# Four-level MetaFormer stack with layer norms, token mixers and top-two expert layers

A Trainium2 kernel in raw Bass, and a series of changes to it. Each change is traced through the code, then its result is given.

The kernel carries a [128, 512] fp32 activation, four images of 64 channels and 256 pixels, through four levels, each with its own token mixer and an eight-expert feed-forward layer. Every engine has its own program, and the named semaphores in `S` are what order one engine against another. In `norm` the tensor engine centres the data into `bank[4 + j]`, the scalar engine squares it, the tensor engine averages the squares into `bank[6 + j]`, the scalar engine forms `rstd` through `Ln` and `Exp`, and the vector engine multiplies. In `experts` the hidden matmuls alternate between `both[0]` (banks 0 and 1) and `both[1]` (banks 2 and 3), the scalar engine applies `Gelu`, and `down` projects into `bank[4 + e % 2]`. At levels 1 to 3 the vector and GPSIMD engines sum the routed expert terms.

## The inputs

The reference program's inputs, by name, type and shape:

~~~text
x: float32 [4, 64, 16, 16]
L0_conv_W: float32 [64, 64]
L0_conv_b: float32 [64]
L0_ffn_Wr: float32 [64, 8]
L0_ffn_br: float32 [8]
L0_ffn_W1: float32 [8, 64, 128]
L0_ffn_b1: float32 [8, 128]
L0_ffn_W2: float32 [8, 128, 64]
L0_ffn_b2: float32 [8, 64]
L0_ffn_gamma: float32 [64]
L0_ffn_beta: float32 [64]
L1_conv_w1: float32 [64, 64, 1, 1]
L1_conv_b1: float32 [64]
L1_conv_w3: float32 [64, 64, 3, 3]
L1_conv_b3: float32 [64]
L1_conv_w5: float32 [64, 64, 5, 5]
L1_conv_b5: float32 [64]
L1_conv_wq: float32 [32, 64, 1, 1]
L1_conv_bq: float32 [32]
L1_conv_wk: float32 [32, 64, 1, 1]
L1_conv_bk: float32 [32]
L1_conv_wv: float32 [64, 64, 1, 1]
L1_conv_bv: float32 [64]
L1_conv_sigma: float32 []
L1_conv_ca_w1: float32 [4, 64, 1, 1]
L1_conv_ca_w2: float32 [64, 4, 1, 1]
L1_conv_sa_w: float32 [1, 2, 7, 7]
L1_conv_tail_w: float32 [64, 128, 1, 1]
L1_conv_tail_b: float32 [64]
L1_ffn_Wg: float32 [64, 8]
L1_ffn_bg: float32 [8]
L1_ffn_W1: float32 [8, 64, 256]
L1_ffn_b1: float32 [8, 256]
L1_ffn_W2: float32 [8, 256, 64]
L1_ffn_b2: float32 [8, 64]
L2_conv_conv_w: float32 [64, 256]
L2_conv_gamma: float32 [64]
L2_conv_beta: float32 [64]
L2_ffn_gate_w: float32 [64, 8]
L2_ffn_gate_b: float32 [8]
L2_ffn_W1: float32 [8, 64, 128]
L2_ffn_b1: float32 [8, 128]
L2_ffn_W2: float32 [8, 128, 64]
L2_ffn_b2: float32 [8, 64]
L3_conv_Wk: float32 [64, 64]
L3_conv_bk: float32 [64]
L3_conv_Wq: float32 [64, 64]
L3_conv_bq: float32 [64]
L3_conv_Wv: float32 [64, 64]
L3_conv_bv: float32 [64]
L3_conv_Wr: float32 [64, 64]
L3_conv_br: float32 [64]
L3_conv_w_dw: float32 [64, 2]
L3_ffn_gate_w: float32 [64, 8]
L3_ffn_gate_b: float32 [8]
L3_ffn_W1: float32 [8, 64, 128]
L3_ffn_b1: float32 [8, 128]
L3_ffn_W2: float32 [8, 128, 64]
L3_ffn_b2: float32 [8, 64]
~~~

## The kernel

This version passes the check below. Parts that the changes do not touch are left out, as marked.

~~~python
import math
import numpy as np
import concourse.bass as bass
from concourse import mybir
from contextlib import ExitStack
BATCH, CH, SIDE = 4, 64, 16
PIX = SIDE * SIDE
HALVES, INNER = 2, BATCH // 2
PART = HALVES * CH
COLS = INNER * PIX
TILES = COLS // 128
EXPERTS, TOP_K = 8, 2
HIDDEN = [128, 256, 128, 128]
PAD_SIDE = SIDE + 4
TAPS = 25
LEVELS = 3
LN_EPS = [1e-6, 1e-5, 1e-5, 1e-6, 1e-5, 1e-6, 1e-5, 1e-6, 1e-5]
def pack_plan():
    plan = {
        "first": [("center", 128), ("average", 128), ("eps6", 1), ("eps5", 1), ("minus_one", 1), ("pad", 1)],
        "l0": [("identity", 128), ("W", 128), ("b_row", 64), ("router", 16), ("router_b", 8), ("e_b1", 8),
               ("e_b2", 8), ("gamma", 1), ("beta", 1), ("rank", 64)],
# ... lines 23 to 39 left out
def metaformer(nc, a):
    F32, F16, BF16 = mybir.dt.float32, mybir.dt.float16, mybir.dt.bfloat16
    ALU, ACT, AX = mybir.AluOpType, mybir.ActivationFunctionType, mybir.AxisListType.X
    mm, tr = nc.tensor.matmul, nc.tensor.transpose
    act = nc.scalar.activation
    V, G = nc.vector, nc.gpsimd
    SPANS, WIDTHS = pack_plan()
    with ExitStack() as ctx:
        def sb(name, shape, dt=F32):
            return ctx.enter_context(nc.sbuf_tensor(name, shape, dt))
        def sem(name):
            return ctx.enter_context(nc.semaphore(name))
        both = [ctx.enter_context(nc.psum_tensor(f"banks{2 * i}{2 * i + 1}", [128, 1024], F32)) for i in range(2)]
        bank = [both[i // 2][:, (i % 2) * 512:(i % 2 + 1) * 512] for i in range(4)]
        bank += [ctx.enter_context(nc.psum_tensor(f"bank{i}", [128, 512], F32)) for i in range(4, 8)]
# ... lines 55 to 73 left out
        rstd = sb("rstd", [PART, COLS])
        normed = 3 * [sb(f"normed{k}", [PART, COLS]) for k in range(3)]
        x = [x_in] + (3 * [sb(f"x{k}", [PART, COLS]) for k in range(3)])[:8]
        split_x = [sb(f"split_x{h}", [128, COLS], F16) for h in range(HALVES)]
        padded = [sb(f"padded{h}", [128, INNER * PAD_SIDE * PAD_SIDE], F16) for h in range(HALVES)]
        hidden = [sb(f"hidden{i}", [128, 2 * COLS]) for i in range(3)]
        last_wide = sb("last_wide", [PART, COLS])
        term_odd = sb("term_odd", [PART, COLS])
        total_odd = sb("total_odd", [PART, COLS])
        term = [sb(f"term{i}", [PART, COLS]) for i in range(2)]
        total = sb("total", [PART, COLS])
        def P(p, name):
            o, w = SPANS[p][name]
            return pack[p][:, o:o + w]
        def chunk(t, j):
            return t[:, j * PIX:(j + 1) * PIX]
        def tile(t, i):
            return t[:, i * 128:(i + 1) * 128]
        names = """act_chain ao_ps att_exp att_in att_ps attn bn_ab bn_out bn_ps bn_rstd bn_stats bn_var borders_zero c_tok
            ca_cl ca_e ca_h ca_in ca_r ca_s cbam_done conv_done conv_loaded conv_out conv_split ctx_ps
            ctx_sb dist dve_chain e_key e_lev field_bias final_ps first_loaded gated_c gauss_loaded haar
            k_ps l0_exp l0_exp_in l0_loaded l0_mixed l0_q l0_relu l0_rn l0_rs2 l0_sim l0_simsq l0_t
            l0_t_rows l0_term l0_x1b l0_xn l1_loaded l2_loaded l3_loaded lap_ps lap_sb ln_centered ln_out
            ln_rstd ln_squared ln_variance mix_ps mix_w moe_gelu moe_hidden moe_term moe_total moe_wide
            moe_y moe_y_sb neg_scale nonlocal_in out_stored pool_chain pool_setup q_exp q_in q_ps q_sb qc_ps
            qc_sb qk_done qk_lin qk_sb qk_sq route_exp route_logits route_logits0 route_parts route_rows
            route_shift route_transposed sa_bc sa_cl sa_exp sa_in sa_map sa_ps small_loaded split_hi
            split_lo tail toeplitz_loaded tok_a tok_d tok_ps usum_ready v3_ps v3_rows v_hi v_lo v_rows
            v_rows_ps vtok vtok_ps w0_ps x_loaded x_ready z_ps w1_loaded0 w1_loaded1 w1_loaded2 w1_loaded3
            w2_loaded0 w2_loaded1 w2_loaded2 w2_loaded3 w1_split0 w1_split1 w1_split2 w1_split3""".split()
        S = {n: sem(n) for n in names}
        block = ctx.enter_context(nc.Block())
        @block.sync
        def _(sp):
            sp.dma_start(x_in[:, :], a["x"]).then_inc(S["x_loaded"], 16)
            sp.dma_start(pack["l0"][:, :], a["pack_l0"]).then_inc(S["l0_loaded"], 16)
            sp.dma_start(stage[0][:, :], a["w1_0"]).then_inc(S["w1_loaded0"], 16)
            sp.dma_start(w2[0][:, :], a["w2_0"]).then_inc(S["w2_loaded0"], 16)
            sp.dma_start(conv5[:, :], a["conv5"]).then_inc(S["conv_loaded"], 16)
            sp.dma_start(conv3[:, :], a["conv3"]).then_inc(S["conv_loaded"], 16)
            sp.dma_start(conv1[:, :], a["conv1"]).then_inc(S["conv_loaded"], 16)
            sp.dma_start(stage[1][:, :], a["w1_1"]).then_inc(S["w1_loaded1"], 16)
            sp.dma_start(w2[1][:, :], a["w2_1"]).then_inc(S["w2_loaded1"], 16)
            sp.dma_start(toeplitz[:, :], a["toeplitz"]).then_inc(S["toeplitz_loaded"], 16)
            sp.dma_start(pack["l2"][:, :], a["pack_l2"]).then_inc(S["l2_loaded"], 16)
            sp.dma_start(gauss[:, :], a["gauss"]).then_inc(S["gauss_loaded"], 16)
            for l in (2, 3):
                sp.dma_start(stage[l][:, :], a[f"w1_{l}"]).then_inc(S[f"w1_loaded{l}"], 16)
                sp.dma_start(w2[l][:, :], a[f"w2_{l}"]).then_inc(S[f"w2_loaded{l}"], 16)
            sp.dma_start(pack["l3"][:, :], a["pack_l3"]).then_inc(S["l3_loaded"], 16)
            for j in range(INNER):
                sp.wait_ge(S["x_ready"], 2 * 8 + j + 1 - 2)
                sp.dma_start(a["out"][:, j * PIX:(j + 1) * PIX], chunk(x[8], j)).then_inc(S["out_stored"], 16)
            sp.wait_ge(S["out_stored"], 32)
# ... lines 128 to 149 left out
        R = [sb(f"R{h}", [96, COLS]) for h in range(2)]
        L = [sb(f"L{h}", [96, COLS]) for h in range(2)]
# ... lines 152 to 167 left out
        Z = sb("Z", [128, 8])
# ... lines 169 to 182 left out
        SETUP = 10
        NE = EXPERTS
        def grid(ap):
            return ap.rearrange("p (y x) -> p y x", x=SIDE)
        pads = [padded[h][:, :].rearrange("p (b y x) -> p b y x", b=INNER, y=PAD_SIDE) for h in range(2)]
        def spread_to(ap, n):
            g = ap.shape[1]
            return ap.unsqueeze(2).broadcast_to([ap.shape[0], g, n])
        def repeat(ap, n):
            return ap.unsqueeze(1).broadcast_to([ap.shape[0], n, ap.shape[1]])
        def g8(ap):
            return ap.rearrange("p (g e) -> p g e", e=8)
        class Steps:
            def __init__(self, eng, name):
                self.eng, self.sem, self.n = eng, S[name], 0
            def mark(self, ins):
                ins.then_inc(self.sem, 1)
                self.n += 1
                return self.n
            def link(self, ins):
                self.mark(ins)
                self.eng.wait_ge(self.sem, self.n)
        def x_count(k, j):
            return 2 * (k - 1) + j + 1
        fc_of = [h // 128 for h in HIDDEN]
        unit_base = [sum(NE * fc_of[i] for i in range(l)) for l in range(4)]
        LN_FFN = [1, 4, 6, 8]
        TRANSPOSE_AT = 4
        @block.tensor
        def _(pe):
            def norm(k, src, ready):
                for j in range(INNER):
                    ready(j)
                    mm(bank[4 + j][:, 0:PIX], P("first", "center"), chunk(src, j), start=True, stop=True)\
                        .then_inc(S["ln_centered"], 1)
                for j in range(INNER):
                    pe.wait_ge(S["ln_squared"], 2 * k + j + 1)
                    mm(bank[6 + j][:, 0:PIX], P("first", "average"), chunk(squares, j), start=True, stop=True)\
                        .then_inc(S["ln_variance"], 1)
            def x_ready(k):
                return lambda j: pe.wait_ge(S["x_ready"], x_count(k, j))
            def experts(l, k):
                fc, base = fc_of[l], unit_base[l]
                if l:
                    pe.wait_ge(S["ln_out"], 2 * k + 2)
                    pe.wait_ge(S[f"l{l}_loaded"], 16)
                    for i in range(TILES):
                        last = mm(bank[7][:, i * 16:(i + 1) * 16], tile(normed[k], i), P(f"l{l}", "router"),
                                  start=True, stop=True)
                    last.then_inc(S["route_logits"], 1)
                pe.wait_ge(S["split_lo"], 4 * (l + 1))
                pe.wait_ge(S["split_hi"], 4 * (l + 1))
                pe.wait_ge(S[f"w1_split{l}"], 2)
                pe.wait_ge(S[f"w2_loaded{l}"], 16)
                units = NE * fc
                def wide_at(e):
                    return max(TRANSPOSE_AT + 1 + e // 2, fc * (e - 1) + 1)
                def wide(e):
                    if e == 0:
                        pe.wait_ge(S["route_rows"], l)
                    if e >= 2:
                        pe.wait_ge(S["moe_term"], NE * (l - 1) + e - 1)
                    mm(bank[6 + e % 2][:, :], select[0:48, e * 128:(e + 1) * 128], rows[0:48, :],
                       start=True, stop=True).then_inc(S["moe_wide"], 1)
                def down(v):
                    e, f = divmod(v, fc)
                    pe.wait_ge(S["moe_gelu"], base + v + 1)
                    if f == 0 and e >= 2:
                        pe.wait_ge(S["moe_y_sb"], (NE - 1) * l + e - 1)
                    for h in range(HALVES):
                        last = mm(bank[4 + e % 2][64 * h:64 * h + 64, :],
                                  w2[l][:, (f * NE + e) * CH:(f * NE + e + 1) * CH],
                                  hidden[v % 3][:, h * 512:(h + 1) * 512], start=f == 0, stop=f == fc - 1)
                    last.then_inc(S["moe_y"], 1)
                for u in range(units):
                    e, f = divmod(u, fc)
                    if u >= 2:
                        pe.wait_ge(S["moe_gelu"], base + u - 1)
                    at = e * HIDDEN[l] + f * 128
                    for h in range(HALVES):
                        out = both[u % 2][:, h * 512:(h + 1) * 512]
                        mm(out, w1_hi[l][:, at:at + 128], split_x[h][:, :], start=True, stop=False)
                        last = mm(out, w1_lo[l][:, at:at + 128], split_x[h][:, :], start=False, stop=True)
                    last.then_inc(S["moe_hidden"], 1)
                    if u:
                        down(u - 1)
                    if l and u == TRANSPOSE_AT:
                        pe.wait_ge(S["route_parts"], l)
                        for i in range(TILES):
                            last = tr(bank[7][0:48, :].bitcast(BF16)[:, i * 128:(i + 1) * 128],
                                      parts[:, i * 48:(i + 1) * 48], ident16[:, :])
                        last.then_inc(S["route_transposed"], 1)
                    for e in range(NE if l else 0):
                        if wide_at(e) == u:
                            wide(e)
                for e in range(NE if l else 0):
                    if wide_at(e) >= units:
                        wide(e)
                down(units - 1)
            pe.wait_ge(S["first_loaded"], 16)
            norm(0, x[0], lambda j: pe.wait_ge(S["x_loaded"], 16))
            pe.wait_ge(S["l0_loaded"], 16)
            pe.wait_ge(S["ln_out"], 2)
            for i in range(TILES):
                last = mm(tile(bank[4], i), tile(normed[0], i), P("l0", "W"), start=True, stop=True)
            last.then_inc(S["l0_t"], 1)
            for j in range(INNER):
                pe.wait_ge(S["l0_xn"], j + 1)
                for h in range(HALVES):
                    for m in range(2):
                        at = j * PIX + m * 128
                        last = mm(bank[2 * j + h][:, m * PIX:(m + 1) * PIX], unit[64 * h:64 * h + 64, at:at + 128],
                                  chunk(unit, j)[64 * h:64 * h + 64, :], start=True, stop=True)
                    last.then_inc(S["l0_sim"], 1)
            pe.wait_ge(S["l0_t_rows"], 1)
            for j in range(INNER):
                pe.wait_ge(S["l0_simsq"], 2 * j + 2)
                for m in range(2):
                    for h in range(HALVES):
                        at = (2 * j + m) * 128 + 64 * h
                        last = mm(bank[5 + j][64 * h:64 * h + 64, 0:PIX], t_rows[:, at:at + 64],
                                  sq_sim[:, (2 * j + h) * 512 + m * PIX:(2 * j + h) * 512 + (m + 1) * PIX],
                                  start=m == 0, stop=m == 1)
                last.then_inc(S["l0_mixed"], 1)
            norm(1, x[1], x_ready(1))
            pe.wait_ge(S["usum_ready"], 2)
            for j in range(INNER):
                last = mm(bank[7][:, 16 * j:16 * j + 16], usum_wide[:, j * 128:(j + 1) * 128], P("l0", "router"),
                          start=True, stop=True)
            last.then_inc(S["route_logits0"], 1)
            experts(0, 1)
            norm(2, total, lambda j: pe.wait_ge(S["l0_term"], 16 + j + 1))
            norm(3, x[2], x_ready(2))
            pe.wait_ge(S["conv_split"], 2)
            pe.wait_ge(S["borders_zero"], 2)
            pe.wait_ge(S["v_hi"], 4)
            pe.wait_ge(S["v_lo"], 4)
            image = lambda ap: ap.rearrange("p (b y x) -> p b y x", b=INNER, x=SIDE)
            for t in range(TAPS):
                dy, dx = divmod(t, 5)
                for n, w in enumerate((conv_hi, conv_lo)):
                    for h in range(HALVES):
                        last = mm(image(bank[0][64 * h:64 * h + 64, :]), w[:, t * CH:(t + 1) * CH],
                                  pads[h][:, :, dy:dy + SIDE, dx:dx + SIDE],
                                  start=t == 0 and n == 0, stop=t == TAPS - 1 and n == 1)
            last.then_inc(S["conv_done"], 1)
            pe.wait_ge(S["l1_loaded"], 16)
            pe.wait_ge(S["conv_out"], 2)
            for h in range(HALVES):
                last = mm(bank[1][64 * h:64 * h + 64, :], P("l1", f"qk{h}"), O[:, :], start=True, stop=True)
            last.then_inc(S["qk_done"], 1)
            pe.wait_ge(S["ca_in"], 1)
            mm(bank[3][0:8, 0:4], P("l1", "ca1"), stats[:, :], start=True, stop=True).then_inc(S["ca_h"], 1)
            for i in range(TILES):
                last = mm(tile(bank[2], i), tile(O, i), P("l1", "wv"), start=True, stop=True)
            last.then_inc(S["v_rows_ps"], 1)
            pe.wait_ge(S["small_loaded"], 64)
            pe.wait_ge(S["ca_r"], 1)
            mm(bank[3][:, 0:2], ca2[0:8, :], ca_in[:, :], start=True, stop=True).then_inc(S["ca_s"], 1)
            def distances(j):
                for h in range(HALVES):
                    for m in range(2):
                        at = j * PIX + m * 128
                        last = mm(bank[4 + 2 * j + h][:, m * PIX:(m + 1) * PIX], L[h][0:96, at:at + 128],
                                  R[h][0:96, j * PIX:(j + 1) * PIX], start=True, stop=True)
                    last.then_inc(S["dist"], 1)
            pe.wait_ge(S["qk_lin"], 4)
            pe.wait_ge(S["qk_sq"], 4)
            pe.wait_ge(S["pool_setup"], SETUP)
            distances(0)
            pe.wait_ge(S["gated_c"], 2)
            for i in range(TILES):
                last = tr(tile(bank[3], i % 2 * 2 + i // 2), tile(gated, i), P("l0", "identity"))
            last.then_inc(S["c_tok"], 1)
            distances(1)
            pe.wait_ge(S["toeplitz_loaded"], 16)
            pe.wait_ge(S["v_rows"], 1)
            pe.wait_ge(S["sa_in"], 2)
            feats = sa_feat[:, :].rearrange("p (c b n h) -> p c n b h", c=2, b=INNER, n=2)
            for c in range(2):
                for n in range(2):
                    at = 8 * c + 4 * n
                    last = mm(bank[2][0:4, 0:PIX], sa_feat[:, at:at + 4], toeplitz[:, (2 * c + n) * PIX:(2 * c + n + 1) * PIX],
                              start=c + n == 0, stop=c + n == 2)
            last.then_inc(S["sa_ps"], 1)
            pe.wait_ge(S["qk_sb"], 1)
            for j in range(INNER):
                pe.wait_ge(S["attn"], 2 * j + 2)
                for r in range(4):
                    for m in range(2):
                        for h in range(HALVES):
                            i = 2 * j + h
                            at = i * 512 + m * PIX + r
                            last = mm(bank[j][64 * h:64 * h + 64, r * 65:(r + 1) * 65],
                                      attn[:, at:at + 4 * 63 + 1:4],
                                      v_rows[:, (2 * (2 * j + m) + h) * 65:(2 * (2 * j + m) + h + 1) * 65],
                                      start=m == 0, stop=m == 1)
                last.then_inc(S["ao_ps"], 1)
                if j == 0:
                    pe.wait_ge(S["sa_map"], 1)
                    for b in range(INNER):
                        last = mm(bank[3][:, b * PIX:(b + 1) * PIX], spread[0:4, b * 128:(b + 1) * 128],
                                  sa[:, 3 * PIX:4 * PIX], start=True, stop=True)
                    last.then_inc(S["sa_bc"], 1)
            pe.wait_ge(S["cbam_done"], 1)
            for j in range(INNER):
                mm(bank[2 + j][:, 0:PIX], P("l1", "tail0"), chunk(cbam, j), start=True, stop=False)
                pe.wait_ge(S["nonlocal_in"], j + 1)
                mm(bank[2 + j][:, 0:PIX], P("l1", "tail1"), chunk(nonlocal_, j), start=False, stop=True)\
                    .then_inc(S["tail"], 1)
            norm(4, x[3], x_ready(3))
            experts(1, 4)
            norm(5, x[4], x_ready(4))
            pe.wait_ge(S["l2_loaded"], 16)
            pe.wait_ge(S["ln_out"], 12)
            mm(bank[0][:, :], P("l2", "w0"), normed[5][:, :], start=True, stop=True).then_inc(S["w0_ps"], 1)
            pe.wait_ge(S["haar"], 3)
            for i in range(3):
                last = mm(bank[1][:, 0:128], P("l2", f"w{i + 1}"), detail[:, i * 128:(i + 1) * 128],
                          start=i == 0, stop=i == 2)
            last.then_inc(S["z_ps"], 1)
            pe.wait_ge(S["bn_stats"], 1)
            mm(bank[2][:, 0:2], P("l2", "pair_mean"), bn[:, 6:8], start=True, stop=True).then_inc(S["bn_ps"], 1)
            norm(6, x[5], x_ready(5))
            experts(2, 6)
            norm(7, x[6], x_ready(6))
            U = normed[7]
            pe.wait_ge(S["l3_loaded"], 16)
            pe.wait_ge(S["gauss_loaded"], 16)
            pe.wait_ge(S["ln_out"], 16)
            for i in range(TILES):
                last = tr(tile(bank[3], i), tile(U, i), P("l0", "identity"))
            last.then_inc(S["vtok_ps"], 1)
            mm(bank[0][:, :], P("l3", "wk"), U[:, :], start=True, stop=True).then_inc(S["k_ps"], 1)
            for i in range(TILES):
                last = mm(tile(bank[1], i), tile(U, i), P("l3", "wq"), start=True, stop=True)
            last.then_inc(S["q_ps"], 1)
            pe.wait_ge(S["vtok"], 1)
            for j in range(INNER):
                for n in range(2):
                    last = mm(bank[4 + j][:, :], tile(tok["v"], 2 * j + n), gauss[:, n * 512:(n + 1) * 512],
                              start=n == 0, stop=n == 1)
                last.then_inc(S["lap_ps"], 1)
            for i in range(TILES):
                last = mm(tile(bank[2], i), tile(U, i), P("l3", "wv"), start=True, stop=True)
            last.then_inc(S["v3_ps"], 1)
            def to_tokens(b, src, n):
                for i in range(TILES):
                    last = tr(tile(bank[b], i), tile(src, i), P("l0", "identity"))
                last.then_inc(S["tok_ps"], 1)
            pe.wait_ge(S["e_key"], 2)
            to_tokens(0, ekey, 1)
            pe.wait_ge(S["e_lev"], 2)
            to_tokens(6, elev[0], 2)
            pe.wait_ge(S["lap_sb"], 2)
            to_tokens(7, lap[0], 3)
            pe.wait_ge(S["v3_rows"], 1)
            to_tokens(2, lap[1], 4)
            pe.wait_ge(S["e_lev"], 6)
            to_tokens(3, elev[1], 5)
            to_tokens(4, elev[2], 6)
            pe.wait_ge(S["q_sb"], 1)
            for i in range(TILES):
                last = tr(tile(bank[1], i), tile(qtok[3], i), P("l0", "identity"))
            last.then_inc(S["qc_ps"], 1)
            pe.wait_ge(S["tok_a"], 2)
            for j in range(INNER):
                for n in range(2):
                    i = 2 * j + n
                    last = mm(bank[5][:, j * 128:(j + 1) * 128], tile(tok["value"], i), tile(tok["ek"], i),
                              start=n == 0, stop=n == 1)
            last.then_inc(S["ctx_ps"], 1)
            pe.wait_ge(S["tok_a"], 4)
            pe.wait_ge(S["tok_d"], 2)
            for j in range(INNER):
                for v, (en, ln) in enumerate((("e0", "v"), ("e1", "l1"), ("e2", "l2"))):
                    for n in range(2):
                        i = 2 * j + n
                        last = mm(bank[6 + j][:, v * 128:(v + 1) * 128], tile(tok[en], i), tile(tok[ln], i),
                                  start=n == 0, stop=n == 1)
                last.then_inc(S["att_ps"], 1)
            pe.wait_ge(S["ctx_sb"], 2)
            for j in range(INNER):
                last = mm(bank[0][:, j * 64:(j + 1) * 64], ctx_bd[:, j * 128:(j + 1) * 128], wr_scaled[:, :],
                          start=True, stop=True)
            last.then_inc(S["mix_ps"], 1)
            pe.wait_ge(S["qc_sb"], 1)
            for j in range(INNER):
                pe.wait_ge(S["mix_w"], 2 * j + 2)
                mm(bank[1 + j][:, 0:PIX], mix_bd[:, j * 128:(j + 1) * 128], chunk(query, j), start=True, stop=True)\
                    .then_inc(S["final_ps"], 1)
            norm(8, x[7], x_ready(7))
            experts(3, 8)
        @block.scalar
        def _(sc):
            sc.dma_start(pack["first"][:, :], a["pack_first"]).then_inc(S["first_loaded"], 16)
            nc.scalar.preload_act_table_set("natural_log_exp_and_others")
            st = Steps(sc, "act_chain")
            def norm(k):
                eps = P("first", "eps6" if LN_EPS[k] == 1e-6 else "eps5")
                for j in range(INNER):
                    sc.wait_ge(S["ln_centered"], 2 * k + j + 1)
                    act(chunk(squares, j), bank[4 + j][:, 0:PIX], ACT.Square).then_inc(S["ln_squared"], 1)
                marks = []
                for j in range(INNER):
                    sc.wait_ge(S["ln_variance"], 2 * k + j + 1)
                    marks.append(st.mark(act(chunk(log_var, j), bank[6 + j][:, 0:PIX], ACT.Ln, bias=eps)))
                for j in range(INNER):
                    sc.wait_ge(st.sem, marks[j])
                    act(chunk(rstd, j), chunk(log_var, j), ACT.Exp, scale=-0.5).then_inc(S["ln_rstd"], 1)
            def split(k, l):
                nc.scalar.preload_act_table_set("gelu_and_others")
                for j in range(INNER):
                    sc.wait_ge(S["ln_out"], 2 * k + j + 1)
                    for h in range(HALVES):
                        act(chunk(split_x[h], j)[64 * h:64 * h + 64, :], chunk(normed[k], j)[64 * h:64 * h + 64, :],
                            ACT.Copy).then_inc(S["split_hi"], 1)
            def tanh_half(out, in_):
                return act(out, in_, ACT.Tanh, scale=0.5)
            def experts(l, between):
                fc, base = fc_of[l], unit_base[l]
                for u in range(NE * fc):
                    e, f = divmod(u, fc)
                    sc.wait_ge(S["moe_hidden"], base + u + 1)
                    if u >= 3:
                        sc.wait_ge(S["moe_y"], base + u - 2)
                    act(hidden[u % 3][:, :], both[u % 2][:, :], ACT.Gelu,
                        bias=P(f"l{l}", "e_b1")[:, e * fc + f:e * fc + f + 1]).then_inc(S["moe_gelu"], 1)
                    between(u)
                    if u and u % fc == 0:
                        e = u // fc - 1
                        sc.wait_ge(S["moe_y"], base + u)
                        act(y_sb[e], bank[4 + e % 2][:, :], ACT.Identity, bias=P(f"l{l}", "e_b2")[:, e:e + 1])\
                            .then_inc(S["moe_y_sb"], 1)
                nc.scalar.preload_act_table_set("natural_log_exp_and_others")
            def route_exp(l):
                def step(u):
                    if u == 0:
                        sc.wait_ge(S["route_shift"], l)
                        tanh_half(rt["exp"][:, :], rt["shifted"][:, :]).then_inc(S["route_exp"], 1)
                return step
# ... lines 524 to 536 left out
            def image_routing(u):
                if u < 3:
                    sc.wait_ge(S["l0_exp_in"], u + 1)
                    a_in, a_out = (("shifted", "prob"), ("shifted2", "prob2"), ("shifted3", "exp3"))[u]
                    tanh_half(l0[a_out][:, :], l0[a_in][:, :]).then_inc(S["l0_exp"], 1)
# ... lines 542 to 599 left out
            for n, (b, name) in enumerate(((0, "ek"), (6, "e0"), (3, "e1"), (4, "e2"))):
                sc.wait_ge(S["tok_ps"], (1, 2, 5, 6)[n])
                act(tok[name][:, :], bank[b][:, :], ACT.Copy).then_inc(S["tok_a"], 1)
            sc.wait_ge(S["att_in"], 1)
            act(att[2][:, :], att[1][:, :], ACT.Exp).then_inc(S["att_exp"], 1)
            norm(8)
            split(8, 3)
            experts(3, route_exp(3))
        @block.vector
        def _(ve):
            st = Steps(ve, "dve_chain")
            TT, TS, STT = V.tensor_tensor, V.tensor_scalar, V.scalar_tensor_tensor
            def rmax(out, in_):
                return V.tensor_reduce(out, in_, AX, ALU.max)
            def rsum(out, in_):
                return V.tensor_reduce(out, in_, AX, ALU.add)
            def norm(k):
                for j in range(INNER):
                    ve.wait_ge(S["ln_rstd"], 2 * k + j + 1)
                    TT(chunk(normed[k], j), bank[4 + j][:, 0:PIX], chunk(rstd, j), ALU.mult).then_inc(S["ln_out"], 1)
            def split(k, l):
                for j in range(INNER):
                    for h in range(HALVES):
                        ve.wait_ge(S["split_hi"], 4 * l + 2 * j + h + 1)
                        here, other = slice(64 * h, 64 * h + 64), slice(64 - 64 * h, 128 - 64 * h)
                        TT(chunk(split_x[h], j)[other, :], chunk(normed[k], j)[here, :], chunk(split_x[h], j)[here, :],
                           ALU.subtract).then_inc(S["split_lo"], 1)
            def top2(logit, groups, rank):
                st.link(rmax(rs_["peak"][:, 0:groups], g8(logit)))
                n = groups * 8
# ... lines 630 to 642 left out
            def exp_of(t, n):
                st.link(TS(rt["rem"][:, 0:n], t, -1.0, 1.0, ALU.mult, ALU.add))
                st.link(V.reciprocal(rt["rem2"][:, 0:n], rt["rem"][:, 0:n]))
                st.link(STT(t, t, 1.0, rt["rem2"][:, 0:n], ALU.add, ALU.mult))
# ... lines 647 to 668 left out
            def experts(l):
                base, odd, k = unit_base[l] + NE * fc_of[l], total_odd, NE * (l - 1)
                for e in range(NE - 1):
                    w = bank[6 + e % 2]
                    ve.wait_ge(S["moe_wide"], k + e + 1)
                    ve.wait_ge(S["moe_y_sb"], (NE - 1) * l + e + 1)
                    if e % 2 == 0 and e >= 4:
                        ve.wait_ge(S["moe_total"], NE // 2 * (l - 1) + e // 2 - 1)
                    out = term[e // 2 % 2] if e % 2 == 0 else odd if e == 1 else term_odd
                    TT(out[:, :], y_sb[e], w[:, :], ALU.mult).then_inc(S["moe_term"], 1)
                    if e % 2 and e > 1:
                        ve.wait_ge(S["moe_term"], k + e + 1)
                        st.link(TT(odd[:, :], odd[:, :], term_odd[:, :], ALU.add))
                ve.wait_ge(S["moe_wide"], k + NE)
                V.tensor_copy(last_wide[:, :], bank[7][:, :]).then_inc(S["moe_term"], 1)
                ve.wait_ge(S["moe_total"], NE // 2 * l)
                st.link(TT(odd[:, :], odd[:, :], total[:, :], ALU.add))
                ve.wait_ge(S["moe_term"], k + NE)
                ve.wait_ge(S["moe_y"], base)
                for j in range(INNER):
                    st.link(STT(chunk(term_odd, j), chunk(bank[4 + (NE - 1) % 2], j),
                                P(f"l{l}", "e_b2")[:, NE - 1:NE], chunk(last_wide, j), ALU.add, ALU.mult))
                    TT(chunk(x[2 * l + 2], j), chunk(term_odd, j), chunk(odd, j), ALU.add).then_inc(S["x_ready"], 1)
            ve.wait_ge(S["w1_loaded0"], 16)
            V.tensor_copy(w1_hi[0][:, :], stage[0][:, :]).then_inc(S["w1_split0"], 1)
            ve.wait_ge(S["w1_split0"], 1)
            TT(w1_lo[0][:, :], stage[0][:, :], w1_hi[0][:, :], ALU.subtract).then_inc(S["w1_split0"], 1)
            norm(0)
            for j in range(INNER):
                ve.wait_ge(S["l0_rs2"], j + 1)
                STT(chunk(qnorm, j), bank[6 + j][:, 0:PIX], 1e-16 / CH * LN_EPS[0], chunk(rs2, j), ALU.max, ALU.mult)\
                    .then_inc(S["l0_q"], 1)
            ve.wait_ge(S["l0_loaded"], 16)
            ve.wait_ge(S["l0_t"], 1)
            TT(t_rows[:, :].rearrange("p (g c) -> p g c", c=64), bank[4][:, :].rearrange("p (g c) -> p g c", c=64),
               repeat(P("l0", "b_row"), 8), ALU.add).then_inc(S["l0_t_rows"], 1)
            for j in range(INNER):
                ve.wait_ge(S["l0_rn"], j + 1)
                ve.wait_ge(S["ln_out"], j + 1)
                TT(chunk(unit, j), chunk(normed[0], j), chunk(rnorm, j), ALU.mult).then_inc(S["l0_xn"], 1)
            for i in range(BATCH):
                ve.wait_ge(S["l0_relu"], i + 1)
                cut = slice(i * 512, (i + 1) * 512)
                TT(sq_sim[:, cut], relu_sim[:, cut], relu_sim[:, cut], ALU.mult).then_inc(S["l0_simsq"], 1)
# ... lines 713 to 824 left out
            def normalise(j):
                ve.wait_ge(S["ao_ps"], j + 1)
                got = bank[j][:, 0:4 * 65].rearrange("p (r c) -> p r c", c=65)
                iz = inv_z[:, 4 * j:4 * j + 4]
                st.link(V.reciprocal(iz.unsqueeze(2), got[:, :, 64:65]))
                st.link(TT(chunk(ao_n, j).rearrange("p (r c) -> p r c", c=64), got[:, :, 0:64], spread_to(iz, 64),
                           ALU.mult))
                TT(chunk(nonlocal_, j), chunk(ao_n, j), chunk(O, j), ALU.add).then_inc(S["nonlocal_in"], 1)
# ... lines 833 to 978 left out
        def _(po):
            po.dma_start(pack["l1"][:, :], a["pack_l1"]).then_inc(S["l1_loaded"], 16)
            po.dma_start(select[:, :], a["select"]).then_inc(S["small_loaded"], 16)
            po.dma_start(ident16[:, :], a["identity16"]).then_inc(S["small_loaded"], 16)
            po.dma_start(ca2[:, :], a["ca2"]).then_inc(S["small_loaded"], 16)
            po.dma_start(spread[:, :], a["spread"]).then_inc(S["small_loaded"], 16)
            setup = Steps(po, "pool_setup")
            for h in range(HALVES):
                G.memset(padded[h][:, :], 0.0).then_inc(S["borders_zero"], 1)
                po.wait_ge(S["borders_zero"], h + 1)
            for h in range(HALVES):
                setup.link(G.memset(R[h][64:96, :], 1.0))
                setup.link(G.memset(L[h][32:64, :], 1.0))
            setup.link(G.memset(v_rows[:, :].rearrange("p (g c) -> p g c", c=65)[:, :, 64:65], 1.0))
            setup.link(G.memset(ctx_bd[:, :], 0.0))
            setup.link(G.memset(mix_bd[:, :], 0.0))
            po.wait_ge(S["l1_loaded"], 16)
            G.tensor_tensor(sig2[:, :], P("l1", "cb1"), P("l1", "cb3"), ALU.add).then_inc(S["pool_chain"], 1)
            po.wait_ge(S["pool_chain"], 1)
            setup.link(G.tensor_tensor(conv_b[:, :], sig2[:, :], P("l1", "cb5"), ALU.add))
            po.wait_ge(S["conv_loaded"], 48)
            taps = conv5[:, :].rearrange("p (y x o) -> p y x o", y=5, x=5)
            t3 = conv3[:, :].rearrange("p (y x o) -> p y x o", y=3, x=3)
            for y in range(3):
                G.tensor_tensor(taps[:, 1 + y, 1:4, :], taps[:, 1 + y, 1:4, :], t3[:, y, :, :], ALU.add)\
                    .then_inc(S["pool_chain"], 1)
            po.wait_ge(S["pool_chain"], 4)
            G.tensor_tensor(taps[:, 2, 2, :], taps[:, 2, 2, :], conv1[:, :], ALU.add).then_inc(S["pool_chain"], 1)
            po.wait_ge(S["pool_chain"], 5)
            G.tensor_copy(conv_hi[:, :], conv5[:, :]).then_inc(S["conv_split"], 1)
            po.wait_ge(S["conv_split"], 1)
            G.tensor_tensor(conv_lo[:, :], conv5[:, :], conv_hi[:, :], ALU.subtract).then_inc(S["conv_split"], 1)
            po.wait_ge(S["l0_loaded"], 16)
            po.wait_ge(S["x_ready"], 2)
            G.tensor_scalar(x1_beta[:, :], x[1][:, :], P("l0", "beta"), None, ALU.add).then_inc(S["l0_x1b"], 1)
            def split_weights(l):
                po.wait_ge(S[f"w1_loaded{l}"], 16)
                G.tensor_copy(w1_hi[l][:, :], stage[l][:, :]).then_inc(S[f"w1_split{l}"], 1)
                po.wait_ge(S[f"w1_split{l}"], 1)
                G.tensor_tensor(w1_lo[l][:, :], stage[l][:, :], w1_hi[l][:, :], ALU.subtract)\
                    .then_inc(S[f"w1_split{l}"], 1)
            for l in (1, 2, 3):
                split_weights(l)
            po.wait_ge(S["l3_loaded"], 16)
            G.tensor_tensor(bias_out[:, :], P("l3", "br"), P("l3", "dw0"), ALU.mult).then_inc(S["pool_setup"], 1)
            G.tensor_tensor(wr_scaled[:, :], P("l3", "wr"), P("l3", "dw0_row"), ALU.mult).then_inc(S["pool_setup"], 1)
            def accumulate(l):
                before = NE // 2 * (l - 1)
                for n in range(NE // 2):
                    if n:
                        po.wait_ge(S["moe_total"], before + n)
                    po.wait_ge(S["moe_term"], NE * (l - 1) + 2 * n + 1)
                    G.tensor_tensor(total[:, :], (total if n else x[2 * l + 1])[:, :], term[n % 2][:, :], ALU.add)\
                        .then_inc(S["moe_total"], 1)
            for l in (1, 2, 3):
                accumulate(l)
def _stacked_rows(m):
    return np.concatenate([m, m], axis=0)
def _both_halves(m):
    r, c = m.shape
    out = np.zeros((2 * r, 2 * c), m.dtype)
    out[:r, :c] = m
    out[r:, c:] = m
    return out
def _column(v):
    return _stacked_rows(v.reshape(-1, 1))
def _row(v):
    return np.tile(v.reshape(1, -1), (128, 1))
# ... lines 1047 to 1067 left out
def kernel(**inputs):
# ... lines 1069 to 1075 left out
    halves = np.tile(np.eye(64, dtype=np.float32), (2, 2)) * np.float32(0.5)
# ... lines 1077 to 1079 left out
    vals["l0"] = {"identity": eye, "W": _both_halves(v["L0_conv_W"].T), "b_row": _row(v["L0_conv_b"]),
                  "router": _both_halves(v["L0_ffn_Wr"]), "router_b": _row(v["L0_ffn_br"]),
                  "gamma": _column(v["L0_ffn_gamma"]), "beta": _column(v["L0_ffn_beta"]),
                  "rank": _row(np.tile(np.arange(8, 0, -1), 8))}
# ... lines 1084 to 1086 left out
    vals["l1"] = {"cb1": _column(v["L1_conv_b1"]), "cb3": _column(v["L1_conv_b3"]),
                  "cb5": _column(v["L1_conv_b5"]), "sigma": np.tile(v["L1_conv_sigma"].reshape(1, 1), (128, 1)),
# ... lines 1089 to 1143 left out
    for name, arr in arrays.items():
        arr = np.ascontiguousarray(arr)
        sent[f"in_{name}"] = arr
        aps[name] = nc.dram_tensor(f"in_{name}", arr.shape, mybir.dt.from_np(arr.dtype), kind="ExternalInput").ap()
    aps["out"] = nc.dram_tensor("out_x", (128, 512), mybir.dt.float32, kind="ExternalOutput").ap()
# ... lines 1149 to 1152 left out
~~~

## The check

Each version is built for the chip and then run in the instruction-level simulator with its race detector on. The run must end, and the outputs must be finite and agree with the reference within bounds. A version can fail by a data race (a PSUM bank conflict among them), a semaphore race, a deadlock, NaN or inf, wrong values, a read of memory that it has not written, or a refusal by the build. The simulator fills memory that was never written with NaN and refuses most reads of bytes that still belong to an earlier tile.

## Change 1, to the kernel above

This one passes the check and is taken as given; a later change starts from it.

~~~diff
--- before.py
+++ after.py
@@ -77,6 +77,7 @@
         split_x = [sb(f"split_x{h}", [128, COLS], F16) for h in range(HALVES)]
         padded = [sb(f"padded{h}", [128, INNER * PAD_SIDE * PAD_SIDE], F16) for h in range(HALVES)]
         hidden = [sb(f"hidden{i}", [128, 2 * COLS]) for i in range(3)]
+        idle_work = sb("idle_work", [128, 512], BF16)
         last_wide = sb("last_wide", [PART, COLS])
         term_odd = sb("term_odd", [PART, COLS])
         total_odd = sb("total_odd", [PART, COLS])
@@ -89,18 +90,19 @@
             return t[:, j * PIX:(j + 1) * PIX]
         def tile(t, i):
             return t[:, i * 128:(i + 1) * 128]
-        names = """act_chain ao_ps att_exp att_in att_ps attn bn_ab bn_out bn_ps bn_rstd bn_stats bn_var borders_zero c_tok
-            ca_cl ca_e ca_h ca_in ca_r ca_s cbam_done conv_done conv_loaded conv_out conv_split ctx_ps
-            ctx_sb dist dve_chain e_key e_lev field_bias final_ps first_loaded gated_c gauss_loaded haar
-            k_ps l0_exp l0_exp_in l0_loaded l0_mixed l0_q l0_relu l0_rn l0_rs2 l0_sim l0_simsq l0_t
-            l0_t_rows l0_term l0_x1b l0_xn l1_loaded l2_loaded l3_loaded lap_ps lap_sb ln_centered ln_out
-            ln_rstd ln_squared ln_variance mix_ps mix_w moe_gelu moe_hidden moe_term moe_total moe_wide
-            moe_y moe_y_sb neg_scale nonlocal_in out_stored pool_chain pool_setup q_exp q_in q_ps q_sb qc_ps
-            qc_sb qk_done qk_lin qk_sb qk_sq route_exp route_logits route_logits0 route_parts route_rows
-            route_shift route_transposed sa_bc sa_cl sa_exp sa_in sa_map sa_ps small_loaded split_hi
-            split_lo tail toeplitz_loaded tok_a tok_d tok_ps usum_ready v3_ps v3_rows v_hi v_lo v_rows
-            v_rows_ps vtok vtok_ps w0_ps x_loaded x_ready z_ps w1_loaded0 w1_loaded1 w1_loaded2 w1_loaded3
-            w2_loaded0 w2_loaded1 w2_loaded2 w2_loaded3 w1_split0 w1_split1 w1_split2 w1_split3""".split()
+        names = """act_chain ao_ps att_exp att_in att_ps attn bn_ab bn_out bn_ps bn_rstd bn_stats bn_var
+            borders_zero c_tok ca_cl ca_e ca_h ca_in ca_r ca_s cbam_done conv_done conv_loaded conv_out
+            conv_split ctx_ps ctx_sb dist dve_chain e_key e_lev field_bias final_ps first_loaded gated_c
+            gauss_loaded haar idle_work_zero k_ps l0_exp l0_exp_in l0_loaded l0_mixed l0_q l0_relu l0_rn
+            l0_rs2 l0_sim l0_simsq l0_t l0_t_rows l0_term l0_x1b l0_xn l1_loaded l2_loaded l3_loaded lap_ps
+            lap_sb ln_centered ln_out ln_rstd ln_squared ln_variance mix_ps mix_w moe_gelu moe_hidden
+            moe_term moe_total moe_wide moe_y moe_y_sb neg_scale nonlocal_in out_stored pool_chain
+            pool_setup q_exp q_in q_ps q_sb qc_ps qc_sb qk_done qk_lin qk_sb qk_sq route_exp route_logits
+            route_logits0 route_parts route_rows route_shift route_transposed sa_bc sa_cl sa_exp sa_in
+            sa_map sa_ps small_loaded split_hi split_lo tail toeplitz_loaded tok_a tok_d tok_ps usum_ready
+            v3_ps v3_rows v_hi v_lo v_rows v_rows_ps vtok vtok_ps w0_ps w1_loaded0 w1_loaded1 w1_loaded2
+            w1_loaded3 w1_split0 w1_split1 w1_split2 w1_split3 w2_loaded0 w2_loaded1 w2_loaded2 w2_loaded3
+            x_loaded x_ready z_ps""".split()
         S = {n: sem(n) for n in names}
         block = ctx.enter_context(nc.Block())
         @block.sync
~~~

## Change 2, on top of change 1

This one passes the check and is taken as given; later changes start from it.

~~~diff
--- before.py
+++ after.py
@@ -210,17 +210,24 @@
         unit_base = [sum(NE * fc_of[i] for i in range(l)) for l in range(4)]
         LN_FFN = [1, 4, 6, 8]
         TRANSPOSE_AT = 4
+        NORM_TAIL = [8, 7, 0, 7, 7, 7, 7, 7, 7]
         @block.tensor
         def _(pe):
+            def busy(n, out):
+                cols = out.shape[-1]
+                for _ in range(n):
+                    mm(out, idle_work[:, 0:128], idle_work[:, 0:cols], start=True, stop=True)
             def norm(k, src, ready):
                 for j in range(INNER):
                     ready(j)
                     mm(bank[4 + j][:, 0:PIX], P("first", "center"), chunk(src, j), start=True, stop=True)\
                         .then_inc(S["ln_centered"], 1)
+                busy(1, bank[0][:, 0:PIX])
                 for j in range(INNER):
                     pe.wait_ge(S["ln_squared"], 2 * k + j + 1)
                     mm(bank[6 + j][:, 0:PIX], P("first", "average"), chunk(squares, j), start=True, stop=True)\
                         .then_inc(S["ln_variance"], 1)
+                busy(NORM_TAIL[k], bank[0][:, :])
             def x_ready(k):
                 return lambda j: pe.wait_ge(S["x_ready"], x_count(k, j))
             def experts(l, k):
@@ -232,6 +239,7 @@
                         last = mm(bank[7][:, i * 16:(i + 1) * 16], tile(normed[k], i), P(f"l{l}", "router"),
                                   start=True, stop=True)
                     last.then_inc(S["route_logits"], 1)
+                busy(6 if l else 3, bank[0][:, :])
                 pe.wait_ge(S["split_lo"], 4 * (l + 1))
                 pe.wait_ge(S["split_hi"], 4 * (l + 1))
                 pe.wait_ge(S[f"w1_split{l}"], 2)
@@ -281,6 +289,9 @@
                     if wide_at(e) >= units:
                         wide(e)
                 down(units - 1)
+                busy(10, bank[0][:, :])
+            pe.wait_ge(S["idle_work_zero"], 1)
+            busy(11, bank[0][:, :])
             pe.wait_ge(S["first_loaded"], 16)
             norm(0, x[0], lambda j: pe.wait_ge(S["x_loaded"], 16))
             pe.wait_ge(S["l0_loaded"], 16)
@@ -288,6 +299,7 @@
             for i in range(TILES):
                 last = mm(tile(bank[4], i), tile(normed[0], i), P("l0", "W"), start=True, stop=True)
             last.then_inc(S["l0_t"], 1)
+            busy(4, bank[0][:, :])
             for j in range(INNER):
                 pe.wait_ge(S["l0_xn"], j + 1)
                 for h in range(HALVES):
@@ -315,6 +327,7 @@
             experts(0, 1)
             norm(2, total, lambda j: pe.wait_ge(S["l0_term"], 16 + j + 1))
             norm(3, x[2], x_ready(2))
+            busy(8, bank[0][:, :])
             pe.wait_ge(S["conv_split"], 2)
             pe.wait_ge(S["borders_zero"], 2)
             pe.wait_ge(S["v_hi"], 4)
@@ -328,6 +341,7 @@
                                   pads[h][:, :, dy:dy + SIDE, dx:dx + SIDE],
                                   start=t == 0 and n == 0, stop=t == TAPS - 1 and n == 1)
             last.then_inc(S["conv_done"], 1)
+            busy(4, bank[1][:, :])
             pe.wait_ge(S["l1_loaded"], 16)
             pe.wait_ge(S["conv_out"], 2)
             for h in range(HALVES):
@@ -348,6 +362,7 @@
                         last = mm(bank[4 + 2 * j + h][:, m * PIX:(m + 1) * PIX], L[h][0:96, at:at + 128],
                                   R[h][0:96, j * PIX:(j + 1) * PIX], start=True, stop=True)
                     last.then_inc(S["dist"], 1)
+            busy(6, bank[4][:, :])
             pe.wait_ge(S["qk_lin"], 4)
             pe.wait_ge(S["qk_sq"], 4)
             pe.wait_ge(S["pool_setup"], SETUP)
@@ -381,6 +396,7 @@
                                       start=m == 0, stop=m == 1)
                 last.then_inc(S["ao_ps"], 1)
                 if j == 0:
+                    busy(6, bank[3][:, :])
                     pe.wait_ge(S["sa_map"], 1)
                     for b in range(INNER):
                         last = mm(bank[3][:, b * PIX:(b + 1) * PIX], spread[0:4, b * 128:(b + 1) * 128],
@@ -468,6 +484,7 @@
                 last = mm(bank[0][:, j * 64:(j + 1) * 64], ctx_bd[:, j * 128:(j + 1) * 128], wr_scaled[:, :],
                           start=True, stop=True)
             last.then_inc(S["mix_ps"], 1)
+            busy(24, bank[3][:, :])
             pe.wait_ge(S["qc_sb"], 1)
             for j in range(INNER):
                 pe.wait_ge(S["mix_w"], 2 * j + 2)
@@ -691,6 +708,7 @@
                     st.link(STT(chunk(term_odd, j), chunk(bank[4 + (NE - 1) % 2], j),
                                 P(f"l{l}", "e_b2")[:, NE - 1:NE], chunk(last_wide, j), ALU.add, ALU.mult))
                     TT(chunk(x[2 * l + 2], j), chunk(term_odd, j), chunk(odd, j), ALU.add).then_inc(S["x_ready"], 1)
+            V.memset(idle_work[:, :], 0.0).then_inc(S["idle_work_zero"], 1)
             ve.wait_ge(S["w1_loaded0"], 16)
             V.tensor_copy(w1_hi[0][:, :], stage[0][:, :]).then_inc(S["w1_split0"], 1)
             ve.wait_ge(S["w1_split0"], 1)
~~~

## Change 3, on top of change 2

~~~diff
--- before.py
+++ after.py
@@ -327,7 +327,6 @@
             experts(0, 1)
             norm(2, total, lambda j: pe.wait_ge(S["l0_term"], 16 + j + 1))
             norm(3, x[2], x_ready(2))
-            busy(8, bank[0][:, :])
             pe.wait_ge(S["conv_split"], 2)
             pe.wait_ge(S["borders_zero"], 2)
             pe.wait_ge(S["v_hi"], 4)
@@ -341,7 +340,6 @@
                                   pads[h][:, :, dy:dy + SIDE, dx:dx + SIDE],
                                   start=t == 0 and n == 0, stop=t == TAPS - 1 and n == 1)
             last.then_inc(S["conv_done"], 1)
-            busy(4, bank[1][:, :])
             pe.wait_ge(S["l1_loaded"], 16)
             pe.wait_ge(S["conv_out"], 2)
             for h in range(HALVES):
@@ -419,8 +417,10 @@
                 last = mm(bank[1][:, 0:128], P("l2", f"w{i + 1}"), detail[:, i * 128:(i + 1) * 128],
                           start=i == 0, stop=i == 2)
             last.then_inc(S["z_ps"], 1)
+            busy(18, bank[3][:, :])
             pe.wait_ge(S["bn_stats"], 1)
             mm(bank[2][:, 0:2], P("l2", "pair_mean"), bn[:, 6:8], start=True, stop=True).then_inc(S["bn_ps"], 1)
+            busy(14, bank[3][:, :])
             norm(6, x[5], x_ready(5))
             experts(2, 6)
             norm(7, x[6], x_ready(6))
@@ -459,6 +459,7 @@
             pe.wait_ge(S["e_lev"], 6)
             to_tokens(3, elev[1], 5)
             to_tokens(4, elev[2], 6)
+            busy(5, bank[5][:, :])
             pe.wait_ge(S["q_sb"], 1)
             for i in range(TILES):
                 last = tr(tile(bank[1], i), tile(qtok[3], i), P("l0", "identity"))
~~~

The change removes the `busy` calls before and after the convolution and adds two on `bank[3]` around the `bn_stats` step and one on `bank[5]` before the `q_sb` wait. Two things are to be checked: whether all reads of the `lap_ps` result in `bank[5]` end before its `busy`, and whether `bank[3]` holds nothing still needed when its `busy` calls run.

The `lap_ps` matmuls fill `bank[4]` and `bank[5]`, one increment for each j. Before `to_tokens(7, lap[0], 3)` and `to_tokens(2, lap[1], 4)` stands `pe.wait_ge(S["lap_sb"], 2)`. `to_tokens` walks all four tiles, and the version it starts from passes, so both chunks of both `lap` tensors are finished there. After `e_lev` reaches 6, `to_tokens(4, elev[2], 6)` overwrites `bank[4]`, the first chunk's part of the same result, already in the version it starts from. `busy(5, bank[5][:, :])` follows it in tensor program order, behind the same waits, and `ctx_ps` later overwrites the bank with `start=n == 0`.

`bank[3]` is the second half of `both[1]`. In `experts(1, 4)`, fc is 2 and there are 16 units; the last `down` waits for `moe_gelu` at 8 + 16 = 24, so every `Gelu` read of `both[1]` is over. From there `norm(5)`, `w0_ps`, `z_ps` and `bn_ps` write banks 4 to 7, 0, 1 and 2. The calls of 18 and 14 matmuls overwrite nothing that is needed, and `experts(2, 6)` restarts the bank with `start=True`. The removed calls carried no increment.

Verdict: it passes the check.

Result: the version passed the check.

## Change 4, on top of change 2

~~~diff
--- before.py
+++ after.py
@@ -239,7 +239,6 @@
                         last = mm(bank[7][:, i * 16:(i + 1) * 16], tile(normed[k], i), P(f"l{l}", "router"),
                                   start=True, stop=True)
                     last.then_inc(S["route_logits"], 1)
-                busy(6 if l else 3, bank[0][:, :])
                 pe.wait_ge(S["split_lo"], 4 * (l + 1))
                 pe.wait_ge(S["split_hi"], 4 * (l + 1))
                 pe.wait_ge(S[f"w1_split{l}"], 2)
@@ -289,9 +288,6 @@
                     if wide_at(e) >= units:
                         wide(e)
                 down(units - 1)
-                busy(10, bank[0][:, :])
-            pe.wait_ge(S["idle_work_zero"], 1)
-            busy(11, bank[0][:, :])
             pe.wait_ge(S["first_loaded"], 16)
             norm(0, x[0], lambda j: pe.wait_ge(S["x_loaded"], 16))
             pe.wait_ge(S["l0_loaded"], 16)
@@ -419,8 +415,10 @@
                 last = mm(bank[1][:, 0:128], P("l2", f"w{i + 1}"), detail[:, i * 128:(i + 1) * 128],
                           start=i == 0, stop=i == 2)
             last.then_inc(S["z_ps"], 1)
+            busy(18, bank[3][:, :])
             pe.wait_ge(S["bn_stats"], 1)
             mm(bank[2][:, 0:2], P("l2", "pair_mean"), bn[:, 6:8], start=True, stop=True).then_inc(S["bn_ps"], 1)
+            busy(14, bank[3][:, :])
             norm(6, x[5], x_ready(5))
             experts(2, 6)
             norm(7, x[6], x_ready(6))
@@ -459,6 +457,7 @@
             pe.wait_ge(S["e_lev"], 6)
             to_tokens(3, elev[1], 5)
             to_tokens(4, elev[2], 6)
+            busy(5, bank[5][:, :])
             pe.wait_ge(S["q_sb"], 1)
             for i in range(TILES):
                 last = tr(tile(bank[1], i), tile(qtok[3], i), P("l0", "identity"))
~~~

The change removes the `busy` calls in `experts`, and the initial `busy` with its `idle_work_zero` wait, and adds three on `bank[3]` and `bank[5]`. Two things are to be checked: whether earlier results in `bank[3]` and `bank[5]` have been read before the new calls overwrite them, and whether the memset of `idle_work` is ordered before the first remaining `busy` that reads it.

`bank[3]` last held a hidden result of `experts(1, 4)`; its final `down` waits for `moe_gelu` at 8 + 16 = 24, so all `Gelu` reads are over before the two new calls. `bank[5]` held half of the `lap_ps` result, and its call stands behind `lap_sb` at 2 and `e_lev` at 6, after `bank[4]`, the other half, has been overwritten.

`V.memset(idle_work[:, :], 0.0)` raises `idle_work_zero`, and the deleted `pe.wait_ge(S["idle_work_zero"], 1)` was the tensor program's only wait on it. The first remaining reader is `busy(1, bank[0][:, 0:PIX])` inside `norm(0)`, which takes `idle_work[:, 0:128]` and `idle_work[:, 0:256]`. In front of it stand `first_loaded` at 16 and `x_loaded` at 16, both raised by DMAs. The tensor engine's first wait on vector work is `ln_out` at 2, after `norm(0)` has ended.

The matmul can therefore read the buffer before or during the memset: an unordered write and read of `idle_work`. These products are never used, so a chip's outputs would not change, but the check counts the pair as a data race.

Verdict: it fails with a data race.

Result: the version failed with a data race.

~~~text
RaceCondition: Single-core race (core 0)
READ(idle_work) without proper synchronization with prior op WRITE(idle_work) which is DVE instruction #1, but this READ is only synchronized with DVE instructions through #0.
Prior Instruction I-1448 : DVE Memset out=[dt.uint32@idle_work_set:[[256, 128], [1, 256]]] mode=Const constant=0  update:S[idle_work_zero]++1
Current Instruction I-81 :  PE Matmult out=[dt.float32@banks01_set:[[1024, 128], [1, 256]]] in=[dt.bfloat16@idle_work_set:[[512, 128], [1, 256]], dt.bfloat16@idle_work_set:[[512, 128], [1, 128]]] start_tensor_calc=True stop_tensor_calc=True tile_size=(128, 128) tile_position=(0, 0) 
~~~

## Change 5, on top of change 2

~~~diff
--- before.py
+++ after.py
@@ -222,12 +222,10 @@
                     ready(j)
                     mm(bank[4 + j][:, 0:PIX], P("first", "center"), chunk(src, j), start=True, stop=True)\
                         .then_inc(S["ln_centered"], 1)
-                busy(1, bank[0][:, 0:PIX])
                 for j in range(INNER):
                     pe.wait_ge(S["ln_squared"], 2 * k + j + 1)
                     mm(bank[6 + j][:, 0:PIX], P("first", "average"), chunk(squares, j), start=True, stop=True)\
                         .then_inc(S["ln_variance"], 1)
-                busy(NORM_TAIL[k], bank[0][:, :])
             def x_ready(k):
                 return lambda j: pe.wait_ge(S["x_ready"], x_count(k, j))
             def experts(l, k):
@@ -419,8 +417,10 @@
                 last = mm(bank[1][:, 0:128], P("l2", f"w{i + 1}"), detail[:, i * 128:(i + 1) * 128],
                           start=i == 0, stop=i == 2)
             last.then_inc(S["z_ps"], 1)
+            busy(18, bank[3][:, :])
             pe.wait_ge(S["bn_stats"], 1)
             mm(bank[2][:, 0:2], P("l2", "pair_mean"), bn[:, 6:8], start=True, stop=True).then_inc(S["bn_ps"], 1)
+            busy(14, bank[3][:, :])
             norm(6, x[5], x_ready(5))
             experts(2, 6)
             norm(7, x[6], x_ready(6))
@@ -459,6 +459,7 @@
             pe.wait_ge(S["e_lev"], 6)
             to_tokens(3, elev[1], 5)
             to_tokens(4, elev[2], 6)
+            busy(5, bank[5][:, :])
             pe.wait_ge(S["q_sb"], 1)
             for i in range(TILES):
                 last = tr(tile(bank[1], i), tile(qtok[3], i), P("l0", "identity"))
~~~

The change removes both `busy` calls from `norm` on the tensor engine and adds two on `bank[3]` around the `bn_stats` step and one on `bank[5]` before the `q_sb` wait. Two things are to be checked: whether all readers of `bank[3]` from `experts(1, 4)` and earlier have finished before its `busy` calls, and whether the `lap_ps` result in `bank[5]` has been consumed before its `busy`.

In `experts(1, 4)` the odd units write `both[1]`, banks 2 and 3, and the scalar `Gelu` reads them. With `unit_base[1]` = 8 and 16 units, `down(units - 1)` waits for `moe_gelu` at 24, so the last of those reads has ended. Results from before that expert layer were already overwritten by these hidden matmuls in the version it starts from. `norm(5)` then uses banks 4 to 7, `w0_ps` bank 0, `z_ps` bank 1 and `bn_ps` bank 2. Both `busy` calls on `bank[3]` find nothing pending, and `experts(2, 6)` restarts the bank with `start=True`.

`lap_ps` is raised once for `bank[4]` and once for `bank[5]`. The tensor engine waits for `lap_sb` at 2 before it transposes `lap[0]` and `lap[1]`, four tiles each, so both chunks of each are finished. It then waits for `e_lev` at 6, and `to_tokens(4, elev[2], 6)` overwrites `bank[4]`, the other part of the same result. `busy(5, bank[5][:, :])` comes behind all of these.

The calls taken out of `norm` carried neither waits nor increments, so no count moves. The first reader of `idle_work` is still `busy(11, bank[0][:, :])`, behind the `idle_work_zero` wait.

Verdict: it passes the check.

Result: the version passed the check.
